# A change to a kernel

A Trainium2 kernel in raw Bass. Each change is traced through the code before it is run; then its result is given, and at the end why.

## The inputs

From the reference program:

~~~python
kernel_name = 'mk_audio_tower_d2_tok_audfeat768_r4_f1310f'
~~~

The reference program's inputs, by name, type and shape:

~~~text
x: float32 [16, 512, 192]
L0_tok_w_qkv: float32 [576, 192]
L0_tok_b_qkv: float32 [576]
L0_tok_w_proj: float32 [192, 192]
L0_tok_b_proj: float32 [192]
L0_attn_qkv_w: float32 [576, 192]
L0_attn_qkv_b: float32 [576]
L0_attn_qkv_B: float32 [576, 192]
L0_attn_proj_w: float32 [192, 192]
L0_attn_proj_b: float32 [192]
L0_attn_proj_B: float32 [192, 192]
L0_ffn_ln1_g: float32 [192]
L0_ffn_ln1_b: float32 [192]
L0_ffn_qkv_w: float32 [192, 576]
L0_ffn_proj_w: float32 [192, 192]
L0_ffn_proj_b: float32 [192]
L0_ffn_ln2_g: float32 [192]
L0_ffn_ln2_b: float32 [192]
L0_ffn_gate_w: float32 [192, 8]
L0_ffn_gate_b: float32 [8]
L0_ffn_w1: float32 [8, 192, 768]
L0_ffn_b1: float32 [8, 768]
L0_ffn_w2: float32 [8, 768, 192]
L0_ffn_b2: float32 [8, 192]
L1_attn_w_qkv: float32 [576, 192]
L1_attn_w_proj: float32 [192, 192]
L1_attn_b_proj: float32 [192]
L1_ffn_w1: float32 [768, 192]
L1_ffn_b1: float32 [768]
L1_ffn_w2: float32 [192, 768]
L1_ffn_b2: float32 [192]
~~~

## The kernel

This version passes the check below. Parts that the changes do not touch are left out, as marked.

~~~python
from contextlib import ExitStack
import numpy as np
import concourse.bass as bass
from concourse import mybir
from concourse.alu_op_type import AluOpType as ALU
ACT = mybir.ActivationFunctionType
F32 = mybir.dt.float32
BF16 = mybir.dt.bfloat16
I32 = mybir.dt.int32
U32 = mybir.dt.uint32
X = mybir.AxisListType.X
P = 128
B = 16
N_IN = 512
C = 192
HEADS = 12
HD = C // HEADS
STRIDE = 4
# ... lines 19 to 21 left out
GROUPS = 3
# ... lines 23 to 26 left out
TG = 512
# ... lines 28 to 30 left out
OT_REG = 0.1
SINKHORN_ITERS = 10
DIAG_VAL = 1000.0
Q_EPS = 1e-8
# ... lines 35 to 58 left out
OFFSET = {}
# ... lines 60 to 64 left out
def build(nc, x, packed, w1, w2, out):
    with ExitStack() as ctx:
# ... lines 67 to 69 left out
        def shared(name):
            part, _, stage = name.partition("_")
# ... lines 72 to 76 left out
        def after(name, n):
            return sem(name), n + B * shared(name)[1]
        def sem(name):
            name = shared(name)[0]
            if name not in sems:
                sems[name] = ctx.enter_context(nc.semaphore(name))
            return sems[name]
        ps = [ctx.enter_context(nc.psum_tensor(f"ps{s}", [P, 4, 512], F32)) for s in range(STREAMS)]
        consts = sb("consts", [P, PACKED])
        def const(name):
            at, rows, cols = OFFSET[name]
# ... lines 88 to 91 left out
        identb = sb("identb", [P, P], BF16)
        diag_off = sb("diag_off", [P, GROUPS, P], BF16)
        diag_one = sb("diag_one", [P, P])
# ... lines 95 to 118 left out
        neg_reg = sb("neg_reg", [P, 1])
# ... lines 120 to 127 left out
        bufs = []
# ... lines 129 to 178 left out
        def dve_stats(dve, part, s, n, keep):
            b = bufs[s]
            nc.vector.bn_stats(b.stats[:, 0:6], b.t1).then_inc(sem(f"{part}_stats"), 1)
            nc.vector.tensor_copy(keep, b.t1).then_inc(sem(f"{part}_kept"), 1)
            dve.wait_ge(*after(f"{part}_stats", n))
            nc.vector.tensor_scalar(allstats[:, bass.ds(n - 1, 1), :].rearrange("p o c -> p (o c)"),
                                    b.stats[:, 0:6], 1.0, None, ALU.mult).then_inc(sem(f"{part}_mv"), 1)
        def rsqrt_steps(y, v, t):
            yield lambda: nc.vector.tensor_scalar(y.bitcast(I32), v.bitcast(I32), -0.5, 1597463007.0,
                                                  ALU.mult, ALU.add)
            for _ in range(3):
                yield lambda: nc.vector.tensor_tensor(t, y, y, ALU.mult)
                yield lambda: nc.vector.scalar_tensor_tensor(out=t, in0=t, scalar=-0.5, in1=v, op0=ALU.mult,
                                                             op1=ALU.mult)
                yield lambda: nc.vector.scalar_tensor_tensor(out=y, in0=t, scalar=1.5, in1=y, op0=ALU.add,
                                                             op1=ALU.mult)
        def dve_normalize(dve, pre, s, n, src, dst):
            nc.vector.tensor_scalar(dst, src, meanvar[:, bass.ds(n - 1, 1), 0:1].rearrange("p o c -> p (o c)"),
                                    rstd[:, bass.ds(n - 1, 1)], ALU.subtract, ALU.mult).then_inc(
                                        sem(f"{pre}_xn"), 1)
        def pe_turn(pe, wait, done, s, n, src, bank):
            pe.wait_ge(*after(wait, n))
            for c in range(2):
                last = nc.tensor.transpose(ps[s][0:HC, bank, c * P:(c + 1) * P],
                                           src[:, c * HC:(c + 1) * HC], ident[:, :])
            last.then_inc(sem(done), 1)
        def act_turned(act, wait, done, s, n, dst, bank, gain=None, bias=None):
            act.wait_ge(*after(wait, n))
            if gain is None:
                nc.scalar.activation(dst, ps[s][0:HC, bank, 0:2 * P].rearrange("p (c n) -> p c n", c=2),
                                     ACT.Copy).then_inc(sem(done), 1)
                return
            for c in range(2):
                last = nc.scalar.activation(dst[:, c, :], ps[s][0:HC, bank, c * P:(c + 1) * P], ACT.Identity,
                                            bias=bias[:, c:c + 1], scale=gain[:, c:c + 1])
            last.then_inc(sem(done), 1)
        def at_pe_qkv(pe, pre, s, n, w):
            pe.wait_ge(*after(f"{pre}_xT", n))
            xT = bufs[s].xT
            for c in range(2):
                nc.tensor.matmul(ps[s][:, 0, 0:2 * C], xT[:, c, 0:P], w[:, c, 0:2 * C],
                                 start=(c == 0), stop=(c == 1))
            for c in range(2):
                last = nc.tensor.matmul(ps[s][:, 1, 0:C], xT[:, c, 0:P], w[:, c, 2 * C:3 * C],
                                        start=(c == 0), stop=(c == 1))
            last.then_inc(sem(f"{pre}_qkv"), 1)
        def dve_split_v(dve, pre, s, n):
            b = bufs[s]
            nc.vector.tensor_copy(b.v_hi, b.v_ext[:, 0:HEADS, :]).then_inc(sem(f"{pre}_vhi"), 1)
            dve.wait_ge(*after(f"{pre}_vhi", n))
            nc.vector.tensor_tensor(b.v_lo, b.v_ext[:, 0:HEADS, :], b.v_hi, ALU.subtract)
        def at_dve_qkv(dve, pre, s, n, bias):
            b = bufs[s]
            dve.wait_ge(*after(f"{pre}_qkv", n))
            qk = ps[s][:, 0, 0:2 * C].rearrange("p (h d) -> p h d", d=HD)
            v = ps[s][:, 1, 0:C].rearrange("p (h d) -> p h d", d=HD)
            if bias is None:
                nc.vector.tensor_copy(b.qk_pad[:, 0:2 * HEADS, 0:HD], qk)
                last = nc.vector.tensor_copy(b.v_ext[:, 0:HEADS, 0:HD], v)
            else:
                bv = bias.rearrange("p (h d) -> p h d", d=HD)
                nc.vector.tensor_tensor(b.qk_pad[:, 0:2 * HEADS, 0:HD], qk, bv[:, 0:2 * HEADS, :], ALU.add)
                last = nc.vector.tensor_tensor(b.v_ext[:, 0:HEADS, 0:HD], v, bv[:, 2 * HEADS:, :], ALU.add)
# ... lines 242 to 244 left out
        def at_pe_turn_qk(pe, pre, s, n):
            pe.wait_ge(*after(f"{pre}_pad", n))
            b = bufs[s]
            for g in range(2 * GROUPS):
# ... lines 249 to 251 left out
        def at_act_qk(act, pre, s, n):
            b = bufs[s]
            act.wait_ge(*after(f"{pre}_qkturned", n))
            flat = ps[s][:, 0:2, :].rearrange("p b n -> p (b n)")
            nc.scalar.activation(b.kT[:, :, 0, :], flat[:, GROUPS * P:2 * GROUPS * P].rearrange(
                "p (g n) -> p g n", g=GROUPS), ACT.Copy)
            nc.scalar.activation(b.qT, flat[:, 0:GROUPS * P].rearrange("p (g n) -> p g n", g=GROUPS),
# ... lines 259 to 264 stand in the diff
        def score_view(s):
            return ps[s][:, :, 0:GROUPS * P].rearrange("p j (g k) -> p j g k", g=GROUPS)
        def at_pe_scores(pe, pre, s, n):
            b = bufs[s]
            pe.wait_ge(*after(f"{pre}_qkT", n))
            for h in HEAD_ORDER:
                g, r = h // 4, 32 * (h % 4)
                last = nc.tensor.matmul(ps[s][:, h % 4, g * P:(g + 1) * P], b.qT[r:r + HD, g, :],
                                        b.kT[r:r + HD, g, 0, :], start=True, stop=True)
            last.then_inc(sem(f"{pre}_scores"), 1)
        def dve_softmax_shift(dve, wait, pre, s, n, sc, a, g, keys):
            b = bufs[s]
            dve.wait_ge(*after(wait, n))
            for k in range(a):
                last = nc.vector.tensor_reduce(b.mx[:, k * g:(k + 1) * g], sc[:, k], X, ALU.max)
# ... lines 280 to 282 left out
            for k in range(a):
                last = nc.vector.tensor_tensor(p4[:, k], sc[:, k],
                                               b.mx[:, k * g:(k + 1) * g].unsqueeze(2).to_broadcast([P, g, keys]),
                                               ALU.subtract)
            last.then_inc(sem(f"{pre}_shifted"), 1)
        def act_exp(act, pre, s, n):
            act.wait_ge(*after(f"{pre}_shifted", n))
            nc.scalar.activation(bufs[s].p, bufs[s].p, ACT.Exp, scale=SCALE).then_inc(sem(f"{pre}_probs"), 1)
# ... lines 291 to 296 left out
        def act_probs(act, pre, s, n):
            act.wait_ge(*after(f"{pre}_pturned", n))
            nc.scalar.activation(bufs[s].pT[:, 0:8 * P],
                                 ps[s][:, 0:2, :].rearrange("p b n -> p (b n)"),
                                 ACT.Copy).then_inc(sem(f"{pre}_pT_a"), 1)
        def dve_probs(dve, pre, s, n):
            dve.wait_ge(*after(f"{pre}_pturned", n))
            nc.vector.tensor_copy(bufs[s].pT[:, 8 * P:12 * P], ps[s][:, 2, :]).then_inc(sem(f"{pre}_pT_b"), 1)
# ... lines 305 to 308 left out
        def at_dve_probs(dve, pre, s, n):
            dve.wait_ge(*after(f"{pre}_pT_hi", n))
            nc.vector.tensor_tensor(bufs[s].pT_lo, ps[s][:, 0:3, :].rearrange("p b n -> p (b n)"),
                                    bufs[s].pT_hi, ALU.subtract).then_inc(sem(f"{pre}_pT_lo"), 1)
# ... lines 313 to 323 left out
        def dve_softmax_norm(dve, pre, s, n, at=0):
# ... lines 325 to 327 left out
            nc.vector.reciprocal(b.rec[:, :], o[:, :, HD]).then_inc(sem(f"{pre}_rec"), 1)
# ... lines 329 to 332 left out
        def pe_project(pe, pre, s, n, w):
            pe.wait_ge(*after(f"{pre}_onT", n))
            for c in range(2):
                last = nc.tensor.matmul(ps[s][:, 1, 0:C], bufs[s].onT[:, c, :], w[:, c, :],
                                        start=(c == 0), stop=(c == 1))
            last.then_inc(sem(f"{pre}_proj"), 1)
# ... lines 339 to 354 left out
        def _(sp):
            sp.dma_start(consts[:, :], packed[:, :]).then_inc(sem("consts_loaded"), 16)
            for s in range(STREAMS):
                sp.dma_start(bufs[s].xT, x[s]).then_inc(sem(f"tok_x{s}"), 16)
# ... lines 359 to 398 left out
        def _(pool):
            nc.gpsimd.memset(ident[:, :], 0.0).then_inc(sem("mask_zero"), 1)
            nc.gpsimd.memset(identb[:, :], 0.0).then_inc(sem("mask_zero"), 1)
            nc.gpsimd.memset(diag_off[:, :, :], 0.0).then_inc(sem("mask_zero"), 1)
            nc.gpsimd.memset(diag_one[:, :], 0.0).then_inc(sem("mask_zero"), 1)
# ... lines 404 to 436 left out
        def _(pe):
# ... lines 438 to 442 left out
            def tok_qk(s, n, dma):
                pe.wait_ge(sem(f"tok_x{s}"), dma)
                xT = bufs[s].xT
                for part in range(2):
                    o = tiles(s, 2 * part, STRIDE)
                    for t in range(STRIDE):
                        for c in range(2):
                            cols = slice(t, N_IN, STRIDE) if part == 0 else slice(t * P, (t + 1) * P)
# ... lines 451 to 453 left out
                    last.then_inc(sem(f"tok_{'qk'[part]}"), 1)
# ... lines 455 to 473 left out
            def tok_scores(s, n, half):
# ... lines 475 to 489 left out
                last.then_inc(sem(f"tok{half}_scores"), 1)
            def tok_pv(s, n, half):
                b = bufs[s]
                pe.wait_ge(*after(f"tok{half}_pT_a", n))
                pe.wait_ge(*after(f"tok{half}_pT_b", n))
                pT = b.pT.rearrange("p (l h n) -> p l h n", l=6, h=2)
# ... lines 496 to 504 left out
                last.then_inc(sem(f"tok{half}_pv" if half == 0 else "tok_pv"), 1)
            with pe.Fori(0, B - STREAMS + 1, STREAMS) as i:
# ... lines 507 to 515 left out
                both(lambda s, n: pe_project(pe, "tok", s, n, tok_pw), i + 1)
                pe.wait_ge(sem("tok_h"), i + STREAMS)
            for pre, w, pw in (("at", chunks("at_w"), chunks("at_pw")), ("ff", chunks("ff_w"), chunks("ff_pw"))):
                with pe.Fori(0, B - STREAMS + 1, STREAMS) as i:
                    both(lambda s, n: pe_turn(pe, f"{pre}_xn", f"{pre}_xturned", s, n, bufs[s].xn, 0), i + 1)
# ... lines 521 to 525 left out
                    both(lambda s, n: pe_turn(pe, f"{pre}_on", f"{pre}_oturned", s, n, bufs[s].on, 0), i + 1)
                    both(lambda s, n: pe_project(pe, pre, s, n, pw), i + 1)
            with pe.Fori(0, B - STREAMS + 1, STREAMS) as i:
                both(lambda s, n: pe_turn(pe, "ff2_xn", "ff2_xturned", s, n, bufs[s].xn, 0), i + 1)
                def gate(s, n):
                    pe.wait_ge(*after("ff2_xT", n))
                    for c in range(2):
                        last = nc.tensor.matmul(ps[s][:, 1, 0:EXPERTS], bufs[s].xT[:, c, 0:P],
# ... lines 534 to 537 left out
            with pe.Fori(0, B - STREAMS + 1, STREAMS) as i:
# ... lines 539 to 542 left out
                def bias2(s, n):
                    pe.wait_ge(*after("moe_cwT", n))
                    nc.tensor.matmul(ps[s][:, 1, 0:C], bufs[s].onT[0:EXPERTS, 0, :], const("b2"),
# ... lines 546 to 549 left out
            with pe.Fori(0, EXPERTS - 1, 2) as e:
                for k in range(2):
                    pe.wait_ge(sem(f"moe_w1_{k}"), e * 8 + 16)
                    pe.wait_ge(sem(f"moe_w2_{k}"), e * 8 + 16)
                    for g in range(NG):
                        moe_up(pe, e, k, g)
                        if g > 0:
# ... lines 557 to 588 stand in the diff
                if it == 0:
                    pe.wait_ge(*after("l1_kernel_lo", n))
                else:
                    pe.wait_ge(sem("l1_xlo"), halfs(n, it - 1))
                for k in range(HEADS):
                    for part in (b.hi, b.lo):
                        last = nc.tensor.matmul(ps[s][:, 3, SUMS + 2 * k:SUMS + 2 * k + 2],
                                                part[:, k * P:(k + 1) * P], b.x_parts[:, k, :],
                                                start=(part is b.hi), stop=(part is b.lo))
                last.then_inc(sem("l1_sums"), 1)
            def l1_turn_u(s, n):
# ... lines 600 to 608 stand in the diff
            def l1_turn_max(s, n):
                pe.wait_ge(*after("l1_rowmax", n))
                nc.tensor.transpose(ps[s][0:HEADS, 3, 0:P], bufs[s].stats12, ident[:, :]).then_inc(
                    sem("l1_maxturned"), 1)
            def l1_spread_max(s, n):
# ... lines 614 to 660 stand in the diff
            p0 = ps[0]
            pe.wait_ge(sem("q_wmax"), 1)
            for c in range(2):
                last = nc.tensor.transpose(p0[0:HC, 3, c * P:(c + 1) * P], wmax[:, c * HC:(c + 1) * HC], ident[:, :])
            last.then_inc(sem("q_wmaxturned"), 1)
# ... lines 666 to 678 left out
            for c in range(2):
                for m in range(HT):
                    nc.tensor.transpose(tb[0:HC, c, m * P:(m + 1) * P], w1_q[:, m, c * HC:(c + 1) * HC],
                                        identb[:, :])
            for c in range(2):
                for m in range(HT):
                    last = nc.tensor.transpose(tb[:, 2 + m // 3, (m % 3) * C + c * HC:(m % 3) * C + (c + 1) * HC],
                                               w2_q[:, c, m * P:(m + 1) * P], identb[0:HC, 0:HC])
# ... lines 687 to 726 left out
        def _(act):
# ... lines 728 to 739 left out
            for pre in ("at", "ff"):
                with act.Fori(0, B - STREAMS + 1, STREAMS) as i:
                    gain, bias = (const("ln1_g"), const("ln1_b")) if pre == "ff" else (None, None)
                    both(lambda s, n: act_turned(act, f"{pre}_xturned", f"{pre}_xT", s, n,
                                                 bufs[s].xT[:, :, 0:P], 0, gain, bias), i + 1)
# ... lines 745 to 747 left out
                    both(lambda s, n: act_turned(act, f"{pre}_oturned", f"{pre}_onT", s, n, bufs[s].onT, 0), i + 1)
            with act.Fori(0, B - STREAMS + 1, STREAMS) as i:
                both(lambda s, n: act_turned(act, "ff2_xturned", "ff2_xT", s, n, bufs[s].xT[:, :, 0:P], 0,
                                             const("ln2_g"), const("ln2_b")), i + 1)
                def keep(s, n):
                    act.wait_ge(*after("ff2_xT", n))
                    for c in range(2):
                        last = nc.scalar.activation(featT[:, c, bass.ds((i + s) * P, P)],
                                                    bufs[s].xT[:, c, 0:P], ACT.Copy)
# ... lines 757 to 760 left out
            nc.scalar.activation(gw[:, :, 1:2], gw[:, :, 3:4], ACT.Exp).then_inc(sem("moe_gapexp"), 1)
            with act.Fori(0, B - STREAMS + 1, STREAMS) as i:
                def cwT(s, n):
                    act.wait_ge(*after("moe_cwturned", n))
                    nc.scalar.activation(bufs[s].onT[0:EXPERTS, 0, :], ps[s][0:EXPERTS, 0, 0:P],
# ... lines 766 to 768 left out
            with act.Fori(0, EXPERTS - 1, 2) as e:
                for k in range(2):
# ... lines 771 to 773 left out
                    for g in range(NG):
                        act.wait_ge(sem("moe_out"), e * B + k * B + g * 4 + 4)
                        for m in range(HT):
                            act.wait_ge(sem("moe_hidden"), e * (NG * HT) + k * NG * HT + g * HT + m + 1)
                            nc.scalar.activation(he[g % 2][:, m, :], ps[0][:, (g * HT + m) % 4, :], ACT.Gelu,
                                                 bias=b1cur[:, k, m:m + 1]).then_inc(
# ... lines 780 to 795 stand in the diff
                                     ACT.Copy).then_inc(sem("l1_uT"), 1)
            def probs(s, n):
                act.wait_ge(*after("l1_z", n))
                nc.scalar.activation(bufs[s].hi, bufs[s].pT, ACT.Exp).then_inc(sem("l1_probs_hi"), 1)
                act.wait_ge(*after("l1_probs_hi", n))
                nc.scalar.activation(bufs[s].pT, bufs[s].pT, ACT.Exp).then_inc(sem("l1_probs"), 1)
# ... lines 802 to 815 stand in the diff
                    act.wait_ge(*after("q_xturned", n))
                    for c in range(2):
                        last = nc.scalar.activation(featT[:, c, bass.ds((i + s) * P, P)],
                                                    ps[s][0:HC, 0, c * P:(c + 1) * P], ACT.Copy)
# ... lines 820 to 822 left out
            for g in range(NG):
                for m in range(HT):
                    k = g * HT + m
                    act.wait_ge(sem("q_up"), k + 1)
                    nc.scalar.activation(gelu_out[:, m, g * TG:(g + 1) * TG], ps[k % 8 // 4][:, k % 4, :],
                                         ACT.Gelu, bias=const("q_b1")[:, m:m + 1],
                                         scale=small[:, 48 + m:49 + m]).then_inc(sem("q_gelu"), 1)
        @block.vector
        def _(dve):
            for s in range(STREAMS):
                nc.vector.memset(bufs[s].qk_pad, 0.0).then_inc(sem("pads_ready"), 1)
                nc.vector.memset(bufs[s].v_ext, 1.0).then_inc(sem("pads_ready"), 1)
            nc.vector.memset(neg_reg[:, :], -1.0 / OT_REG).then_inc(sem("pads_ready"), 1)
# ... lines 836 to 843 left out
            def residual(pre, s, n, h, bias):
                dve.wait_ge(*after(f"{pre}_proj", n))
                nc.vector.tensor_tensor(bufs[s].t1, ps[s][:, 1, 0:C], bias, ALU.add).then_inc(sem(f"{pre}_biased"), 1)
                dve.wait_ge(*after(f"{pre}_biased", n))
                nc.vector.tensor_tensor(bufs[s].t1, h, bufs[s].t1, ALU.add).then_inc(sem(f"{pre}_h"), 1)
            tok_b = const("tok_b")
            def tok_pool(s, n):
                dve.wait_ge(*after("tok_q", n))
                q4 = ps[s][:, 0:2, :].rearrange("p b n -> p (b n)").rearrange("p (t n) -> p n t", t=STRIDE)
                nc.vector.tensor_reduce(bufs[s].xn, q4[:, 0:C, :], X, ALU.max).then_inc(sem("tok_pooled"), 1)
# ... lines 854 to 875 left out
            def tok_qT(s, n):
                dve.wait_ge(*after("tok_turned", n))
                nc.vector.tensor_copy(bufs[s].qT, ps[s][:, 3, 0:GROUPS * P].rearrange(
                    "p (g n) -> p g n", g=GROUPS)).then_inc(sem("tok_qT"), 1)
            with dve.Fori(0, B - STREAMS + 1, STREAMS) as i:
# ... lines 881 to 890 left out
                def tok_out(s, n):
                    dve.wait_ge(*after("tok_proj", n))
                    nc.vector.tensor_tensor(bufs[s].t1, ps[s][:, 1, 0:C], const("tok_pb"), ALU.add).then_inc(sem("tok_h"), 1)
# ... lines 894 to 896 left out
            def rstd_all(part):
                dve.wait_ge(*after(f"{part}_mv", B))
# ... lines 899 to 917 left out
            with dve.Fori(0, B - STREAMS + 1, STREAMS) as i:
                def own_residual(s, n):
                    nc.vector.tensor_scalar(bufs[s].t1, row(n),
                                            meanvar[:, bass.ds(n - 1, 1), 0:1].rearrange("p o c -> p (o c)"),
                                            rstd[:, bass.ds(n - 1, 1)], ALU.subtract, ALU.mult).then_inc(
# ... lines 923 to 927 left out
            with dve.Fori(0, B - STREAMS + 1, STREAMS) as i:
# ... lines 929 to 933 left out
                def ff_out(s, n):
# ... lines 935 to 937 left out
                    nc.vector.tensor_tensor(row(n), row(n), bufs[s].t1, ALU.add).then_inc(sem("ff_sum"), 1)
                both(ff_out, i + 1)
            rstd_all("n3")
            with dve.Fori(0, B - STREAMS + 1, STREAMS) as i:
                both(lambda s, n: dve_normalize(dve, "ff2", s, n, row(n, x3), bufs[s].xn), i + 1)
                def take_logits(s, n):
                    dve.wait_ge(*after("ff_logits", n))
                    nc.vector.tensor_tensor(logits[:, bass.ds(i + s, 1), :].rearrange("p o c -> p (o c)"),
                                            ps[s][:, 1, 0:EXPERTS], const("gate_b"), ALU.add).then_inc(
# ... lines 947 to 965 left out
            link(nc.vector.tensor_tensor(logits[:, :, :], ia, gidx[:, :, 1:2].to_broadcast([P, B, EXPERTS]),
                                         ALU.is_equal))
            link(nc.vector.tensor_tensor(cw[:, :, :], cw[:, :, :], gw[:, :, 2:3].to_broadcast([P, B, EXPERTS]),
                                         ALU.mult))
            link(nc.vector.tensor_tensor(logits[:, :, :], logits[:, :, :],
                                         gw[:, :, 1:2].to_broadcast([P, B, EXPERTS]), ALU.mult))
            nc.vector.tensor_tensor(cw[:, :, :], cw[:, :, :], logits[:, :, :], ALU.add).then_inc(sem("moe_cw"), 1)
            dve.wait_ge(sem("moe_cw"), 1)
            with dve.Fori(0, B - STREAMS + 1, STREAMS) as i:
# ... lines 975 to 979 left out
                def add_bias2(s, n):
                    dve.wait_ge(*after("moe_bias2", n))
                    nc.vector.tensor_tensor(row(n), row(n), ps[s][:, 1, 0:C], ALU.add).then_inc(
# ... lines 983 to 989 left out
            with dve.Fori(0, EXPERTS - 1, 2) as e:
                for k in range(2):
                    nc.vector.tensor_copy(cwcur[:, k, :].unsqueeze(2), cw[:, :, bass.ds(e + k, 1)]).then_inc(
                        sem("moe_cwcur"), 1)
                    dve.wait_ge(sem("moe_cwcur"), e + k + 1)
                    for t in range(B):
                        dve.wait_ge(sem("moe_out"), e * B + k * B + t + 1 + 8)
                        nc.vector.scalar_tensor_tensor(
                            out=hs[:, t, :], in0=ps[1][:, t % 4, 0:C], scalar=cwcur[:, k, t:t + 1],
                            in1=hs[:, t, :], op0=ALU.mult, op1=ALU.add).then_inc(sem("moe_added"), 1)
            dve.wait_ge(sem("moe_added"), EXPERTS * B + 4)
            nc.vector.memset(bufs[0].qk_pad, 0.0)
            nc.vector.memset(bufs[0].v_ext[:, 0:HEADS, :], 1.0)
            for t in range(B):
                nc.vector.bn_stats(allstats[:, t, :], hs[:, t, :]).then_inc(sem("n4_mv"), 1)
            rstd_all("n4")
# ... lines 1006 to 1014 stand in the diff
                                        ALU.add).then_inc(sem("l1_norm2"), 1)
# ... lines 1016 to 1048 stand in the diff
                dve.wait_ge(sem("l1_sums"), half_steps(n, it))
                nc.vector.tensor_reduce(b.n2, ps[s][:, 3, SUMS:SUMS + 2 * HEADS].rearrange(
                    "p (h k) -> p h k", k=2), X, ALU.add).then_inc(sem("l1_summed"), 1)
                dve.wait_ge(sem("l1_summed"), half_steps(n, it))
                if it < 2 * SINKHORN_ITERS - 1:
                    with nc.allow_low_precision(reason="the second part holds what this one leaves"):
                        nc.vector.reciprocal(b.x_parts[:, :, 0], b.n2)
                nc.vector.reciprocal(x, b.n2).then_inc(sem("l1_scaled"), 1)
                dve.wait_ge(sem("l1_scaled"), half_steps(n, it))
                if it < 2 * SINKHORN_ITERS - 1:
                    nc.vector.tensor_tensor(b.x_parts[:, :, 1], x, b.x_parts[:, :, 0],
                                            ALU.subtract).then_inc(sem("l1_xlo"), 1)
            def split_u(s, n):
                b = bufs[s]
                nc.vector.tensor_copy(b.u_parts[:, 0:HEADS], b.rec).then_inc(sem("l1_u0"), 1)
                dve.wait_ge(*after("l1_u0", n))
                nc.vector.tensor_tensor(b.nt, b.rec, b.u_parts[:, 0:HEADS], ALU.subtract).then_inc(
                    sem("l1_ur"), 1)
                dve.wait_ge(*after("l1_ur", n))
                nc.vector.tensor_copy(b.u_parts[:, HEADS:2 * HEADS], b.nt).then_inc(sem("l1_u1"), 1)
# ... lines 1069 to 1084 stand in the diff
                nc.vector.tensor_reduce(b.stats[0:HEADS, 0:1], ps[s][0:HEADS, 3, 0:P], X,
                                        ALU.max).then_inc(sem("l1_headmax"), 1)
                dve.wait_ge(*after("l1_headmax", n))
                nc.vector.reciprocal(b.stats[0:HEADS, 1:2], b.stats[0:HEADS, 0:1]).then_inc(
                    sem("l1_headrec"), 1)
# ... lines 1090 to 1108 stand in the diff
                dve_stats(dve, "n5", s, n, row(n))
            def l1_stage(post, half, pre):
                for it in range(2 * SINKHORN_ITERS):
                    if half:
                        rescale(*half, it)
# ... lines 1114 to 1145 stand in the diff
                both(lambda s, n: dve_normalize(dve, "q", s, n, row(n), bufs[s].xn), i + 1)
                dve.wait_ge(sem("q_featT"), i + STREAMS)
            dve.wait_ge(sem("q_featT"), B)
            A96 = slice(0, HC)
            hi2, lo2, abs2 = small[A96, 0:2], small[A96, 2:4], small[A96, 4:6]
# ... lines 1151 to 1154 left out
            def absmax(dst, src):
                return nc.vector.tensor_reduce(dst, src, X, ALU.max, apply_absolute_value=True)
            nc.vector.tensor_reduce(wmax, w1n.rearrange("p m n -> p n m"), X, ALU.max,
                                    apply_absolute_value=True).then_inc(sem("q_wmax"), 1)
            nc.vector.tensor_reduce(hi2, featT[:, :, :], X, ALU.max)
            link(nc.vector.tensor_reduce(lo2, featT[:, :, :], X, ALU.min))
# ... lines 1161 to 1163 left out
            link(nc.vector.tensor_reduce(wm2, ps[0][A96, 3, 0:2 * P].rearrange("p (c n) -> p c n", c=2), X, ALU.max))
            link(nc.vector.reciprocal(wm2, wm2))
            link(nc.vector.tensor_tensor(wm2, abs2, wm2, ALU.mult))
            for step in rsqrt_steps(abs2, wm2, pw2):
                link(step())
# ... lines 1169 to 1172 left out
            link(nc.vector.tensor_scalar(up2, up2, 1.0, None, ALU.add))
# ... lines 1174 to 1177 left out
            link(nc.vector.reciprocal(rc2, cs2))
# ... lines 1179 to 1183 left out
            def quant_range(pre, rows, at):
# ... lines 1185 to 1191 left out
                sc, lo, hi, rs = (small[:, at + k:at + k + 1] for k in (4, 5, 6, 10))
# ... lines 1193 to 1238 left out
            nc.vector.tensor_reduce(small[:, 30:31], small[:, 64:64 + NG], X, ALU.max).then_inc(sem("q_hmax"), 1)
            dve.wait_ge(sem("q_hmaxturned"), 1)
            nc.vector.tensor_reduce(small[0:1, 31:32], ps[0][0:1, 0, 0:P], X, ALU.max).then_inc(sem("q_hmaxone"), 1)
# ... lines 1242 to 1247 left out
            for g in range(NG):
                part = gelu_out[:, :, g * TG:(g + 1) * TG]
                link(nc.vector.tensor_scalar(part, part, rsh, ROUND, ALU.mult, ALU.add))
                nc.vector.tensor_scalar(hqs[g], part, ROUND, 127.0, ALU.subtract, ALU.min).then_inc(sem("q_hq"), 1)
# ... lines 1252 to 1265 left out
            nc.vector.tensor_tensor(hs[:, :, :], hs[:, :, :], oq, ALU.add).then_inc(sem("result"), 1)
# ... lines 1267 to 1291 left out
    for name, (at, n, cols) in OFFSET.items():
# ... lines 1293 to 1304 left out
~~~

## The check

Each version is built for the chip and then run in the instruction-level simulator with its race detector on. The run must end, and the outputs must be finite and agree with the reference within bounds. A version can fail by a data race, a semaphore race, a deadlock, NaN or inf, wrong values, a read of memory that it has not written, or a refusal by the build. The simulator fills memory that was never written with NaN and refuses most reads of bytes that still belong to an earlier tile. The race detector takes semaphore waits and drains, with what follows from them, as order. Queue order serves between TensorE's matmuls and transposes, except in the row-tile case below; on another engine it does not order a compute instruction's write after an earlier compute instruction's read, whatever the distance. It also counts as data races, when nothing orders them, two engines on one PSUM bank and 32-partition quadrant, reads included; two matmuls from different row tiles of one tiling mode into one bank and quadrant; and two Pool instructions in which different Q7 cores both read or both write the same 16 partitions, the cores being counted from each operand's start partition. A wait on an engine's compute instruction covers its earlier compute instructions. Most reads of SBUF or PSUM bytes last written under another tensor's name are refused, padding included.

## Change 1, to the kernel above

~~~diff
--- before.py
+++ after.py
@@ -259,6 +259,7 @@
                                  ACT.Copy).then_inc(sem(f"{pre}_qkT"), 1)
         HEAD_ORDER = [g * 4 + j for g in range(GROUPS) for j in range(4)]
         SUMS = 400
+        BANK_ORDER = (0, 2, 3, 1)
         TOK_PV = 300
         def place(h):
             return (h % 4) * GROUPS + h // 4
@@ -557,32 +558,30 @@
                             moe_down(pe, e, k, g - 1)
                     moe_down(pe, e, k, NG - 1)
             l1_w, l1_pw = chunks("l1_w"), chunks("l1_pw")
-            def l1_qv(s, n):
-                pe.wait_ge(*after("l1_xT", n))
-                for part in range(2):
-                    for c in range(2):
-                        last = nc.tensor.matmul(ps[s][:, 2, part * C:(part + 1) * C], bufs[s].xT[:, c, 0:P],
-                                                l1_w[:, c, 2 * part * C:(2 * part + 1) * C],
-                                                start=(c == 0), stop=(c == 1))
-                last.then_inc(sem("l1_qv"), 1)
+            def l1_qv(s, n, part, c):
+                if part == 0 and c == 0:
+                    pe.wait_ge(*after("l1_xT", n))
+                last = nc.tensor.matmul(ps[s][:, 2 - part, part * C:(part + 1) * C], bufs[s].xT[:, c, 0:P],
+                                        l1_w[:, c, 2 * part * C:(2 * part + 1) * C],
+                                        start=(c == 0), stop=(c == 1))
+                if c == 1:
+                    last.then_inc(sem("l1_" + "qv"[part]), 1)
             def l1_turn_q(s, n):
                 pe.wait_ge(*after("l1_pad", n))
                 for g in range(GROUPS):
-                    last = nc.tensor.transpose(ps[s][:, 3, g * P:(g + 1) * P],
+                    last = nc.tensor.transpose(ps[s][:, 0, g * P:(g + 1) * P],
                                                bufs[s].qk_pad[:, 4 * g:4 * g + 4, :], ident[:, :])
                 last.then_inc(sem("l1_qturned"), 1)
-            def l1_gram(s, n, j):
-                b = bufs[s]
-                if j == 0:
-                    pe.wait_ge(*after("l1_qT", n))
-                nc.tensor.matmul(ps[s][:, j, 0:GROUPS * P], identb[:, :],
-                                 diag_off[:, :, :].rearrange("p a n -> p (a n)"),
-                                 start=True, stop=False, skip_group_check=True)
-                for g in range(GROUPS):
-                    last = nc.tensor.matmul(ps[s][:, j, g * P:(g + 1) * P], b.qT[32 * j:32 * j + HD, g, :],
-                                            b.qT[32 * j:32 * j + HD, g, :], start=False, stop=True,
-                                            skip_group_check=True)
-                if j == 3:
+            def l1_gram(s, n, j, g):
+                b = bufs[s]
+                if g == 0:
+                    nc.tensor.matmul(ps[s][:, j, 0:GROUPS * P], identb[:, :],
+                                     diag_off[:, :, :].rearrange("p a n -> p (a n)"),
+                                     start=True, stop=False, skip_group_check=True)
+                last = nc.tensor.matmul(ps[s][:, j, g * P:(g + 1) * P], b.qT[32 * j:32 * j + HD, g, :],
+                                        b.qT[32 * j:32 * j + HD, g, :], start=False, stop=True,
+                                        skip_group_check=True)
+                if g == GROUPS - 1:
                     last.then_inc(sem("l1_gram"), 1)
             def l1_half_step(s, n, it):
                 b = bufs[s]
@@ -600,9 +599,10 @@
                 pe.wait_ge(*after("l1_uparts", n))
                 nc.tensor.transpose(ps[s][:, 3, 0:P // 2].bitcast(BF16), bufs[s].u_parts,
                                     identb[:, :]).then_inc(sem("l1_uturned"), 1)
-            def l1_u_rows(s, n):
-                pe.wait_ge(*after("l1_uT", n))
-                for h in range(HEADS):
+            def l1_u_rows(s, n, half):
+                if half == 0:
+                    pe.wait_ge(*after("l1_uT", n))
+                for h in range(8 * half, 8 + 4 * half):
                     last = nc.tensor.matmul(ps[s][:, h // 4, (h % 4) * P:(h % 4 + 1) * P],
                                             pick[:, h, :], bufs[s].uT_parts, start=True, stop=True)
                 last.then_inc(sem("l1_urows"), 1)
@@ -614,47 +614,82 @@
                 pe.wait_ge(*after("l1_maxdiag", n))
                 nc.tensor.matmul(ps[s][:, 3, P:P + HEADS], ones[0:HEADS, :], bufs[s].maxdiag,
                                  start=True, stop=True).then_inc(sem("l1_maxspread"), 1)
-            def l1_pv(s, n):
-                b = bufs[s]
-                pe.wait_ge(*after("l1_probs_lo", n))
+            def l1_pv_diagonal(s, n):
+                nc.tensor.matmul(ps[s][:, 3, 0:HEADS * (HD + 1)], diag_one[:, :], bufs[s].v_ext[:, 0:HEADS, :],
+                                 start=True, stop=False, skip_group_check=True)
+            def l1_pv(s, n, half):
+                b = bufs[s]
                 o = ps[s][:, 3, 0:HEADS * (HD + 1)]
-                nc.tensor.matmul(o, diag_one[:, :], b.v_ext[:, 0:HEADS, :], start=True, stop=False,
-                                 skip_group_check=True)
-                for h in range(HEADS):
+                if half == 0:
+                    pe.wait_ge(*after("l1_probs_lo", n))
+                for h in range(HEADS // 2 * half, HEADS // 2 * (half + 1)):
                     for part in (b.hi, b.lo):
                         for v in (b.v_hi, b.v_lo):
                             last = nc.tensor.matmul(o[:, h * (HD + 1):(h + 1) * (HD + 1)],
                                                     part[:, place(h) * P:(place(h) + 1) * P], v[:, h, :],
                                                     start=False, stop=True, skip_group_check=True)
-                last.then_inc(sem("l1_pv"), 1)
+                if half == 1:
+                    last.then_inc(sem("l1_pv"), 1)
+            def l1_project(s, n, c):
+                if c == 0:
+                    pe.wait_ge(*after("l1_onT", n))
+                last = nc.tensor.matmul(ps[s][:, 1, 0:C], bufs[s].onT[:, c, :], l1_pw[:, c, :],
+                                        start=(c == 0), stop=(c == 1))
+                if c == 1:
+                    last.then_inc(sem("l1_proj"), 1)
             def l1_stage(post, half, pre):
                 for it in range(2 * SINKHORN_ITERS):
                     if half:
                         l1_half_step(*half, it)
+                    if pre and it == 14:
+                        pe.wait_ge(*after("l1_vcopy", pre[1]))
                     if post:
                         if it == 1:
                             l1_turn_u(*post)
-                        if it == 2:
-                            l1_u_rows(*post)
+                        if it in (2, 3):
+                            l1_u_rows(*post, it - 2)
+                        if it == 6:
+                            l1_turn_max(*post)
+                        if it == 7:
+                            l1_spread_max(*post)
+                        if it == 9:
+                            l1_pv_diagonal(*post)
+                        if it in (11, 12):
+                            l1_pv(*post, it - 11)
+                        if it == 13:
+                            pe_turn(pe, "l1_on", "l1_oturned", *post, bufs[post[0]].on, 3)
+                        if it in (14, 15):
+                            l1_project(*post, it - 14)
+                    if pre:
                         if it == 4:
-                            l1_turn_max(*post)
-                        if it == 5:
-                            l1_spread_max(*post)
-                        if it == 8:
-                            l1_pv(*post)
-                        if it == 9:
-                            pe_turn(pe, "l1_on", "l1_oturned", *post, bufs[post[0]].on, 0)
-                        if it == 10:
-                            pe_project(pe, "l1", *post, l1_pw)
-                    if pre:
-                        if it == 5:
                             pe_turn(pe, "l1_xn", "l1_xturned", *pre, bufs[pre[0]].xn, 2)
-                        if it == 6:
-                            l1_qv(*pre)
-                        if it == 12:
+                        if it in (5, 6):
+                            l1_qv(*pre, 0, it - 5)
+                        if it in (8, 10):
+                            l1_qv(*pre, 1, (it - 8) // 2)
+                        if it == 13:
                             l1_turn_q(*pre)
-                        if it in (13, 14, 15, 16):
-                            l1_gram(*pre, it - 13)
+                        if it == 14:
+                            pe.wait_ge(*after("l1_qT", pre[1]))
+                            l1_gram(*pre, 0, 0)
+                            l1_gram(*pre, 0, 1)
+                        if it == 15:
+                            l1_gram(*pre, 0, 2)
+                            l1_gram(*pre, 2, 0)
+                        if it == 16:
+                            l1_gram(*pre, 2, 1)
+                            l1_gram(*pre, 2, 2)
+                        if it == 17:
+                            l1_gram(*pre, 3, 0)
+                            l1_gram(*pre, 3, 1)
+                        if it == 18:
+                            l1_gram(*pre, 3, 2)
+                            if post:
+                                pe.wait_ge(*after("l1_biased", post[1]))
+                            l1_gram(*pre, 1, 0)
+                        if it == 19:
+                            l1_gram(*pre, 1, 1)
+                            l1_gram(*pre, 1, 2)
             sinkhorn_stages(pe, l1_stage)
             with pe.Fori(0, B - STREAMS + 1, STREAMS) as i:
                 both(lambda s, n: pe_turn(pe, "q_xn", "q_xturned", s, n, bufs[s].xn, 0), i + 1)
@@ -780,16 +815,17 @@
                                                      sem("moe_gelu"), 1)
             def qT(s, n):
                 act.wait_ge(*after("l1_qturned", n))
-                nc.scalar.activation(bufs[s].qT, ps[s][:, 3, 0:GROUPS * P].rearrange(
+                nc.scalar.activation(bufs[s].qT, ps[s][:, 0, 0:GROUPS * P].rearrange(
                     "p (g n) -> p g n", g=GROUPS), ACT.Copy).then_inc(sem("l1_qT"), 1)
-            def kernel_exp(s, n):
-                act.wait_ge(*after("l1_gram", n))
-                nc.scalar.activation(bufs[s].hi.rearrange("p (j n) -> p j n", j=4),
-                                     ps[s][:, :, 0:GROUPS * P], ACT.Exp,
-                                     scale=1.0 / OT_REG, bias=neg_reg[:, 0:1])
-                nc.scalar.activation(bufs[s].p.rearrange("p (j n) -> p j n", j=4),
-                                     ps[s][:, :, 0:GROUPS * P], ACT.Exp,
-                                     scale=1.0 / OT_REG, bias=neg_reg[:, 0:1]).then_inc(sem("l1_kernel"), 1)
+            def kernel_exp(s, n, k):
+                b = bufs[s]
+                j = BANK_ORDER[k]
+                act.wait_ge(sem("l1_gram"), n * 4 + (k + 1 - 4))
+                for dst in (b.hi, b.p):
+                    last = nc.scalar.activation(dst[:, j * GROUPS * P:(j + 1) * GROUPS * P],
+                                                ps[s][:, j, 0:GROUPS * P], ACT.Exp,
+                                                scale=1.0 / OT_REG, bias=neg_reg[:, 0:1])
+                last.then_inc(sem("l1_kernel"), 1)
             def uT(s, n):
                 act.wait_ge(*after("l1_uturned", n))
                 nc.scalar.activation(bufs[s].uT_parts, ps[s][0:3 * HEADS, 3, 0:P // 2].bitcast(BF16),
@@ -802,14 +838,15 @@
             def l1_stage(post, half, pre):
                 if post:
                     uT(*post)
-                    probs(*post)
                 if pre:
                     act_turned(act, "l1_xturned", "l1_xT", *pre, bufs[pre[0]].xT[:, :, 0:P], 2)
                 if post:
-                    act_turned(act, "l1_oturned", "l1_onT", *post, bufs[post[0]].onT, 0)
+                    probs(*post)
+                    act_turned(act, "l1_oturned", "l1_onT", *post, bufs[post[0]].onT, 3)
                 if pre:
                     qT(*pre)
-                    kernel_exp(*pre)
+                    for k in range(4):
+                        kernel_exp(*pre, k)
             sinkhorn_stages(act, l1_stage)
             with act.Fori(0, B - STREAMS + 1, STREAMS) as i:
                 def keep(s, n):
@@ -1006,9 +1043,9 @@
             def q_squares(s, n):
                 b = bufs[s]
                 q, q2 = b.p[:, 0:C], b.p[:, C:2 * C]
-                dve.wait_ge(*after("l1_qv", n))
-                nc.vector.tensor_copy(q, ps[s][:, 2, 0:C]).then_inc(sem("l1_q"), 1)
                 dve.wait_ge(*after("l1_q", n))
+                nc.vector.tensor_copy(q, ps[s][:, 2, 0:C]).then_inc(sem("l1_qcopy"), 1)
+                dve.wait_ge(*after("l1_qcopy", n))
                 nc.vector.tensor_tensor(q2, q, q, ALU.mult).then_inc(sem("l1_squares"), 1)
                 dve.wait_ge(*after("l1_squares", n))
                 nc.vector.tensor_reduce(b.n2, q2.rearrange("p (h d) -> p h d", d=HD), X,
@@ -1016,33 +1053,39 @@
                 dve.wait_ge(*after("l1_norm2", n))
             def q_newton(s, n, lo, hi):
                 b = bufs[s]
-                for k, step in enumerate(rsqrt_steps(b.sv, b.n2, b.nt)):
+                for k, step in enumerate(rsqrt_steps(b.stats12, b.n2, b.nt)):
                     if lo <= k < hi:
                         step().then_inc(sem("l1_newton"), 1)
                         dve.wait_ge(sem("l1_newton"), n * 10 + (k + 1 - 10))
-            def q_lengths(s, n):
-                b = bufs[s]
-                nc.vector.tensor_tensor(b.sv, b.sv, b.n2, ALU.mult).then_inc(sem("l1_root"), 1)
+            def q_unit(s, n):
+                b = bufs[s]
+                length = b.stats12
+                nc.vector.tensor_tensor(length, length, b.n2, ALU.mult).then_inc(sem("l1_root"), 1)
                 dve.wait_ge(*after("l1_root", n))
-                nc.vector.tensor_scalar(b.sv, b.sv, Q_EPS, None, ALU.add).then_inc(sem("l1_norm"), 1)
+                nc.vector.tensor_scalar(length, length, Q_EPS, None, ALU.add).then_inc(sem("l1_norm"), 1)
                 dve.wait_ge(*after("l1_norm", n))
-                nc.vector.reciprocal(b.sv, b.sv).then_inc(sem("l1_rnorm"), 1)
-            def q_unit(s, n):
-                b = bufs[s]
+                nc.vector.reciprocal(length, length).then_inc(sem("l1_rnorm"), 1)
                 dve.wait_ge(*after("l1_rnorm", n))
                 nc.vector.tensor_tensor(b.qk_pad[:, 0:HEADS, 0:HD], b.p[:, 0:C].rearrange("p (h d) -> p h d", d=HD),
-                                        b.sv.unsqueeze(2).to_broadcast([P, HEADS, HD]), ALU.mult)
+                                        length.unsqueeze(2).to_broadcast([P, HEADS, HD]),
+                                        ALU.mult).then_inc(sem("l1_pad"), 1)
                 nc.vector.memset(b.x_parts[:, :, 0:1], 1.0)
                 nc.vector.memset(b.x_parts[:, :, 1:2], 0.0)
-                nc.vector.tensor_copy(b.v_ext[:, 0:HEADS, 0:HD],
-                                      ps[s][:, 2, C:2 * C].rearrange("p (h d) -> p h d", d=HD)).then_inc(
-                                          sem("l1_pad"), 1)
-                dve.wait_ge(*after("l1_pad", n))
+            def take_v(s, n):
+                dve.wait_ge(*after("l1_v", n))
+                nc.vector.tensor_copy(bufs[s].v_ext[:, 0:HEADS, 0:HD],
+                                      ps[s][:, 1, C:2 * C].rearrange("p (h d) -> p h d", d=HD)).then_inc(
+                                          sem("l1_vcopy"), 1)
+                dve.wait_ge(*after("l1_vcopy", n))
                 dve_split_v(dve, "l1", s, n)
-            def kernel_lo(s, n):
-                b = bufs[s]
-                dve.wait_ge(*after("l1_kernel", n))
-                nc.vector.tensor_tensor(b.lo, b.p, b.hi, ALU.subtract).then_inc(sem("l1_kernel_lo"), 1)
+            def kernel_lo(s, n, k):
+                b = bufs[s]
+                cols = slice(BANK_ORDER[k] * GROUPS * P, (BANK_ORDER[k] + 1) * GROUPS * P)
+                dve.wait_ge(sem("l1_kernel"), n * 4 + (k + 1 - 4))
+                last = nc.vector.tensor_tensor(b.lo[:, cols], b.p[:, cols], b.hi[:, cols], ALU.subtract)
+                if k == 3:
+                    last.then_inc(sem("l1_kernel_lo"), 1)
+            HALF = HEADS // 2 * P
             def rescale(s, n, it):
                 b = bufs[s]
                 x = b.rec if it % 2 == 0 else b.mx
@@ -1069,16 +1112,22 @@
                 dve.wait_ge(*after("l1_u1", n))
                 nc.vector.tensor_tensor(b.u_parts[:, 2 * HEADS:3 * HEADS], b.nt, b.u_parts[:, HEADS:2 * HEADS],
                                         ALU.subtract).then_inc(sem("l1_uparts"), 1)
-            def transport(s, n):
-                b = bufs[s]
-                dve.wait_ge(*after("l1_urows", n))
-                nc.vector.tensor_tensor(b.pT, b.p, ps[s][:, 0:3, :].rearrange("p b n -> p (b n)"),
+            def transport(s, n, half):
+                b = bufs[s]
+                cols = slice(8 * P * half, (8 + 4 * half) * P)
+                dve.wait_ge(*after("l1_urows", 2 * n + (half - 1)))
+                nc.vector.tensor_tensor(b.pT[:, cols], b.p[:, cols],
+                                        ps[s][:, 0:3, :].rearrange("p b n -> p (b n)")[:, cols],
                                         ALU.mult).then_inc(sem("l1_ku"), 1)
-                dve.wait_ge(*after("l1_ku", n))
-                nc.vector.tensor_reduce(b.stats12, b.pT.rearrange("p (h n) -> p h n", h=HEADS), X,
-                                        ALU.max).then_inc(sem("l1_kumax"), 1)
-                dve.wait_ge(*after("l1_kumax", n))
-                nc.vector.tensor_tensor(b.stats12, b.stats12, b.mx, ALU.mult).then_inc(sem("l1_rowmax"), 1)
+            def row_max(s, n, half):
+                b = bufs[s]
+                dve.wait_ge(*after("l1_ku", 2 * n + (half - 1)))
+                nc.vector.tensor_reduce(b.stats12[:, 6 * half:6 * half + 6],
+                                        b.pT[:, half * HALF:(half + 1) * HALF].rearrange("p (h n) -> p h n", n=P),
+                                        X, ALU.max).then_inc(sem("l1_kumax"), 1)
+                if half == 1:
+                    dve.wait_ge(*after("l1_kumax", 2 * n))
+                    nc.vector.tensor_tensor(b.stats12, b.stats12, b.mx, ALU.mult).then_inc(sem("l1_rowmax"), 1)
             def head_max(s, n):
                 b = bufs[s]
                 dve.wait_ge(*after("l1_maxturned", n))
@@ -1090,19 +1139,26 @@
                 dve.wait_ge(*after("l1_headrec", n))
                 nc.vector.tensor_scalar(b.maxdiag, ident[0:HEADS, 0:HEADS], b.stats[0:HEADS, 1:2], SCALE,
                                         ALU.mult, ALU.mult).then_inc(sem("l1_maxdiag"), 1)
-            def scaled_z(s, n):
-                b = bufs[s]
+            def z_rows(s, n):
                 dve.wait_ge(*after("l1_maxspread", n))
-                nc.vector.tensor_tensor(b.sv, b.mx, ps[s][:, 3, P:P + HEADS], ALU.mult).then_inc(
+                nc.vector.tensor_tensor(bufs[s].sv, bufs[s].mx, ps[s][:, 3, P:P + HEADS], ALU.mult).then_inc(
                     sem("l1_sv"), 1)
                 dve.wait_ge(*after("l1_sv", n))
-                pT3 = b.pT.rearrange("p (h n) -> p h n", h=HEADS)
-                nc.vector.tensor_tensor(pT3, pT3, b.sv.unsqueeze(2).to_broadcast([P, HEADS, P]),
-                                        ALU.mult).then_inc(sem("l1_z"), 1)
-            def probs_lo(s, n):
-                b = bufs[s]
-                dve.wait_ge(*after("l1_probs", n))
-                nc.vector.tensor_tensor(b.lo, b.pT, b.hi, ALU.subtract).then_inc(sem("l1_probs_lo"), 1)
+            def scaled_z(s, n, half):
+                b = bufs[s]
+                z = b.pT[:, half * HALF:(half + 1) * HALF].rearrange("p (h n) -> p h n", n=P)
+                last = nc.vector.tensor_tensor(
+                    z, z, b.sv[:, 6 * half:6 * half + 6].unsqueeze(2).to_broadcast([P, 6, P]), ALU.mult)
+                if half == 1:
+                    last.then_inc(sem("l1_z"), 1)
+            def probs_lo(s, n, half):
+                b = bufs[s]
+                cols = slice(half * HALF, (half + 1) * HALF)
+                if half == 0:
+                    dve.wait_ge(*after("l1_probs", n))
+                last = nc.vector.tensor_tensor(b.lo[:, cols], b.pT[:, cols], b.hi[:, cols], ALU.subtract)
+                if half == 1:
+                    last.then_inc(sem("l1_probs_lo"), 1)
             def l1_out(s, n):
                 residual("l1", s, n, row(n), const("l1_pb"))
                 dve.wait_ge(*after("l1_h", n))
@@ -1114,32 +1170,44 @@
                     if post:
                         if it == 0:
                             split_u(*post)
-                        if it == 2:
-                            transport(*post)
-                        if it == 4:
+                        if it in (2, 3):
+                            transport(*post, it - 2)
+                        if it in (4, 5):
+                            row_max(*post, it - 4)
+                        if it == 6:
                             head_max(*post)
-                        if it == 5:
-                            scaled_z(*post)
                         if it == 7:
-                            probs_lo(*post)
-                        if it == 8:
+                            z_rows(*post)
+                        if it in (7, 8):
+                            scaled_z(*post, it - 7)
+                        if it in (10, 11):
+                            probs_lo(*post, it - 10)
+                        if it == 12:
                             dve_softmax_norm(dve, "l1", *post)
-                        if it == 10:
+                        if it == 15:
                             l1_out(*post)
                     if pre:
                         if it == 3:
                             dve_normalize(dve, "l1", *pre, row(pre[1]), bufs[pre[0]].xn)
                         if it == 6:
                             q_squares(*pre)
-                        if it in (7, 8, 9):
-                            q_newton(*pre, 3 * it - 21, 3 * it - 18)
-                        if it == 10:
-                            q_newton(*pre, 9, 10)
-                            q_lengths(*pre)
-                        if it == 11:
+                        if it in (7, 8):
+                            q_newton(*pre, it - 7, it - 6)
+                        if it == 9:
+                            q_newton(*pre, 2, 6)
+                        if it in (10, 11):
+                            q_newton(*pre, 2 * it - 14, 2 * it - 12)
+                        if it == 12:
                             q_unit(*pre)
+                        if it == 13:
+                            take_v(*pre)
+                        if it == 17:
+                            kernel_lo(*pre, 0)
                         if it == 18:
-                            kernel_lo(*pre)
+                            kernel_lo(*pre, 1)
+                        if it == 19:
+                            kernel_lo(*pre, 2)
+                            kernel_lo(*pre, 3)
             sinkhorn_stages(dve, l1_stage)
             rstd_all("n5")
             with dve.Fori(0, B - STREAMS + 1, STREAMS) as i:
~~~

### Trace

1. Hunks in order.
- `BANK_ORDER = (0, 2, 3, 1)` is added.
- PE `l1_qv` splits by part and c. Q goes to bank 2 columns 0:192 and V to bank 1 columns 192:384; semaphores `l1_q` and `l1_v`.
- PE `l1_turn_q` moves from bank 3 to bank 0. `l1_gram` splits by (j, g) and increments `l1_gram` four times per tile.
- PE `l1_u_rows` splits into halves. `l1_pv` splits into `l1_pv_diagonal` and two halves, bank 3. `l1_project` splits by c, bank 1. The PE `l1_stage` schedule is rewritten.
- ACT: `qT` reads bank 0, `kernel_exp` runs per bank, `probs` follows the xT copy, and the onT copy reads bank 3.
- DVE: `l1_qcopy` and `l1_vcopy` are new, Newton runs in `b.stats12`, `take_v` is split out, `transport`, `row_max`, `scaled_z` and `probs_lo` run in halves, `kernel_lo` in quarters, and the schedule is rewritten.

2. Slices and counts. `range(8 * half, 8 + 4 * half)` gives heads 0..7 (banks 0, 1), then 8..11 (bank 2). `transport` columns are 0:1024, then 1024:1536. `l1_urows` and `l1_ku` get two increments per tile, and `2 * n + (half - 1)` is 1, 2 for n=1, 15, 16 for n=8, and 31, 32 for n=16. `row_max` half 0 reads 0:768, inside the first transport half; half 1 reads 768:1536 after count 2n. These agree. `l1_gram` and `l1_kernel` wait for 4n-3 to 4n: 1..4 for n=1 and 61..64 for n=16. The PE finishes banks in the order 0, 2, 3, 1, as `BANK_ORDER` says. The name mapping in `shared` is left out and is not guessed at.

3. Does Newton in `b.stats12` (DVE it 7) overwrite bytes that the PE still reads in `l1_turn_max` (it 6)? DVE `head_max` at it 6 waits on `l1_maxturned`, which that transpose increments. The order holds before it 7. `b.sv` now belongs to post alone in this span, so `z_rows` and Newton no longer meet.

4. Bank 2: `l1_u_rows` half 1 writes it at it 3, `transport` half 1 reads it, and `pe_turn` writes it at it 4 after `l1_xn`. On DVE, `dve_normalize` follows `transport(*post, 1)` within it 3, so the wait on `l1_xn` covers that read. The Q matmuls then wait on `l1_xT`, the ACT copy out of bank 2. The DVE read of Q precedes `l1_pad`, which leads to `l1_qT` before bank 2's gram. Ordered.

5. Bank 1: V opens its group at it 8 and closes it at it 10. The earlier readers were the transport halves, covered by `l1_xn`. The PE has no other bank 1 matmul between its and 10, so no `first_mm` cuts the group; the Trainium skill's PSUM page says such a clear covers the whole bank. `take_v` reads at it 13, and the PE waits for `l1_vcopy` at it 14 before `l1_project`. The gram in bank 1 starts after `l1_biased`. Ordered.

6. Bank 0 takes `l1_turn_q` at it 13 and is read by ACT `qT`; the gram waits on `l1_qT`. For bank 3, the onT copy ends before `l1_project` passes `l1_onT` at it 14, well before bank 3's gram at it 17. The 32-row gram at row 96 in bank 3 follows `l1_spread_max` at row 0 through DVE and ACT semaphores, so those row tiles are ordered.

7. Could the new order deadlock? ACT runs uT, xT, probs, onT, qT, then kernel_exp. xT needs PE it 4, which needs DVE it 3. probs needs DVE it 8, which needs PE it 7. onT needs PE it 13, which needs DVE it 12. qT needs PE it 13 and `l1_pad` from DVE it 12. At it 19 `kernel_lo(3)` needs PE it 19, which needs only DVE it 18. No cycle in the printed lines.

8. Bank 3 in the first half of the stage. PE writes and DVE reads from it 6 on, in order:
- `l1_turn_max` writes 0:128; `head_max` reads it and increments `l1_maxdiag`.
- `l1_spread_max` waits on `l1_maxdiag` and writes columns 128:140, then increments `l1_maxspread`.
- `z_rows` (DVE it 7) waits on `l1_maxspread` and reads `ps[s][:, 3, P:P + HEADS]`.
- `l1_pv_diagonal` (PE it 9) writes `ps[s][:, 3, 0:HEADS * (HD + 1)]`, columns 0:204, with `start=True`.
The old `l1_pv` began with `pe.wait_ge(*after("l1_probs_lo", n))` before its diagonal matmul. The new diagonal function has no wait; that wait is now in `l1_pv` at it 11. What orders the diagonal after the `z_rows` read?

9. With `half` present, `l1_half_step` at it 9 begins with `pe.wait_ge(sem("l1_xlo"), halfs(n, it - 1))`. That is the DVE `rescale` of it 8, issued after `z_rows` in it 7. The wait covers the read, so a steady stage is safe.

10. With `half` absent: `if half: l1_half_step(*half, it)` is skipped. `sinkhorn_stages` is left out, but the guards on `post`, `half` and `pre` show that each may be empty. A tile's `split_u` at it 0 needs `b.rec` from all twenty of its own rescales. So the last tile, n=16, must get its post in a stage after its half stage, and no tile remains then for `half` or `pre`. In that stage the PE runs: turn_u, u_rows 0 and 1, turn_max, spread_max (last wait: `l1_maxdiag`), then `l1_pv_diagonal` at once. Nothing between spread_max and the diagonal waits on DVE.

11. Does `l1_maxdiag` cover the read? No: `z_rows` waits on `l1_maxspread`, which follows `l1_maxdiag`. Both the diagonal and the DVE read come after spread_max with no order between them. The diagonal also overwrites columns 128:140, so this is a write after an unordered read as well as a same-bank, same-quadrant access by two engines. The Trainium skill's PSUM page says the hardware neither arbitrates nor stalls there.

12. Remaining places, briefly. `kernel_exp` writes `hi` after a gram wait, which covers the earlier `l1_pv` reads on the PE. `probs_lo` half 0 waits on `l1_probs`, and half 1 follows it. `q_unit` puts `l1_pad` on the multiply that writes `qk_pad`, which is what the transpose reads. `kernel_lo` increments only at k == 3, after all four quarters. Operands stay legal: DVE and ACT read PSUM, and matmuls write at most 384 columns for the gram.

13. Weighing: steady stages are ordered throughout, but the drain stage leaves `l1_pv_diagonal` unordered against `z_rows` in bank 3. A detector based on waits would report this on any schedule, before values are compared. The remaining doubt is the unseen stage driver. The forecast is a data race in the final post-only stage.

Verdict before the run: it fails with a data race (chance of passing: 7 in 100).

### Result

The version failed with a data race.

~~~text
PsumBankConflict: PSUM bank conflict (core 0): DVE READ(ps1) and the earlier PE WRITE(ps1) both use PSUM bank 7, partitions 0-31, and nothing orders them: the earlier instruction is PE instruction #15404 and engine DVE is only synchronized with PE instructions through #15403.
Prior Instruction I-3967 :  PE Matmult out=[dt.float32@ps1_set+1536:[[2048, 128], [1, 204]]] in=[dt.float32@arena_set+11904:[[19968, 128], [1, 204]], dt.float32@diag_one_set:[[128, 128], [1, 128]]] start_tensor_calc=True stop_tensor_calc=False tile_size=(128, 128) tile_position=(0, 0) 
Current Instruction I-7069 : DVE TensorTensor wait:S[l1_maxspread]>=16 out=[dt.float32@arena_set+19652:[[19968, 128], [1, 12]]] in=[dt.float32@arena_set+19580:[[19968, 128], [1, 12]], dt.float32@ps1_set+1664:[[2048, 128], [1, 12]]] op=AluOpType.mult  update:S[l1_sv]++1
~~~

## Trying a fix

Steps 8 to 11 found this fault. PE instruction #15404 is the 204-column `l1_pv_diagonal`; the DVE TensorTensor is `z_rows`, ordered only through #15403 by `l1_maxspread` at 16. Bank 7 is bank 3 of `ps1`. The diagonal needs a wait on `l1_sv`.

~~~diff
--- before.py
+++ after.py
@@ -616,4 +616,5 @@
                                  start=True, stop=True).then_inc(sem("l1_maxspread"), 1)
             def l1_pv_diagonal(s, n):
+                pe.wait_ge(*after("l1_sv", n))
                 nc.tensor.matmul(ps[s][:, 3, 0:HEADS * (HD + 1)], diag_one[:, :], bufs[s].v_ext[:, 0:HEADS, :],
                                  start=True, stop=False, skip_group_check=True)
~~~

The multiply in `z_rows` raises `l1_sv` once per tile, so count n covers its read before the diagonal writes, with or without `half`. It runs at DVE iteration 7 and needs PE work only through iteration 7, so the wait at PE iteration 9 closes no cycle. The next increment needs a later `l1_maxspread`, hence no semaphore race. A second fault in a left-out part of the stages remains the main risk. Chance of passing: 88 in 100.

The patched version passed the check.

The pass confirms the fault and shows no second one in the simulator; the patched version was not run on a chip. The patch cures the race: it adds the missing order and keeps the diagonal ahead of the `l1_probs_lo` wait. It gives up the diagonal's overlap with `z_rows` in a stage without `half`; with `half`, `l1_xlo` already ordered them. The wait could also stand at `if it == 9:`.

## Why change 1 failed

The rule comes from the check: two engines on one PSUM bank and quadrant need an order from semaphore waits or drains. Before the change, the `l1_probs_lo` wait ahead of the diagonal gave it.

The values on a chip could be wrong (not run). The Trainium skill's PSUM page says that overlapping accesses raise `PSUM_COLLISION` and spoil reads; without overlap in time, the diagonal can still overwrite the twelve columns before they are read.

The trace in hindsight. Steps 8 to 11 decided it and hold, apart from one detail of step 10. Recounted: 204 columns, 128:140 for the read, `l1_urows` waits 1, 2, then 15, 16 and 31, 32, gram waits 1 to 4 and 61 to 64; all hold. Two details are false, and neither bears on the verdict. Step 10 takes `b.rec` from all twenty rescales, but only the even ones write it, the last at it 18; the odd ones write `b.mx`. Step 5 names both transport halves as readers of bank 1, but half 1 reads columns 1024:1536, which is bank 2 alone.

Step 10 inferred the post-only stage although `sinkhorn_stages` is left out; the wait `>=16` and the pair in the message bear out the last tile. The patched version, with only the `l1_sv` wait added, ran in the simulator without a deadlock and without a report on the bank moves of steps 4 to 6.

To carry over. When a function is split and its first matmul is hoisted ahead of the wait it stood behind, look for what else orders that write after the other engines' earlier accesses to the bank and quadrant, above all in a pipeline's drain stage, where another stage's waits are absent.
